# A change to a kernel

A Trainium2 kernel in Tile. Each change is traced through the code before it is run; then its result is given, and at the end why.

## The inputs

The reference program's inputs, by name, type and shape:

~~~text
L0_attn_x: float32 [32, 256, 128]
L0_attn_norm_gamma: float32 [128]
L0_attn_norm_beta: float32 [128]
L0_attn_in_w: float32 [128, 768]
L0_attn_in_b: float32 [768]
L0_attn_conv_w: float32 [256, 1, 3]
L0_attn_conv_b: float32 [256]
L0_attn_A_log: float32 [256, 64]
L0_attn_B_p: float32 [256, 64]
L0_attn_C_p: float32 [256, 64]
L0_attn_D_p: float32 [256]
L0_attn_out_w: float32 [256, 128]
L0_attn_out_b: float32 [128]
L0_ffn_gate_w: float32 [16, 128]
L0_ffn_Wg: float32 [16, 256, 128]
L0_ffn_Wu: float32 [16, 256, 128]
L0_ffn_Wd: float32 [16, 128, 256]
L0_ffn_Ws_g: float32 [256, 128]
L0_ffn_Ws_u: float32 [256, 128]
L0_ffn_Ws_d: float32 [128, 256]
L1_attn_qkv_w: float32 [128, 384]
L1_attn_qkv_b: float32 [384]
L1_attn_gate_w: float32 [128, 128]
L1_attn_gate_b: float32 [128]
L1_attn_ln_g: float32 [128]
L1_attn_ln_b: float32 [128]
L1_ffn_gate_w: float32 [128, 8]
L1_ffn_gate_b: float32 [8]
L1_ffn_w1: float32 [8, 128, 512]
L1_ffn_b1: float32 [8, 512]
L1_ffn_w2: float32 [8, 512, 128]
L1_ffn_b2: float32 [8, 128]
L1_ffn_ws1: float32 [128, 512]
L1_ffn_bs1: float32 [512]
L1_ffn_ws2: float32 [512, 128]
L1_ffn_bs2: float32 [128]
L2_attn_W_dq: float32 [128, 32]
L2_attn_W_uq: float32 [32, 128]
L2_attn_W_dkv: float32 [128, 32]
L2_attn_W_uk: float32 [32, 128]
L2_attn_W_uv: float32 [32, 128]
L2_attn_W_o: float32 [128, 128]
L2_ffn_base_W: float32 [128, 128]
L2_ffn_base_b: float32 [128]
L2_ffn_shared_A: float32 [16, 128]
L2_ffn_shared_B: float32 [128, 16]
L2_ffn_routed_A: float32 [6, 16, 128]
L2_ffn_routed_B: float32 [6, 128, 16]
L2_ffn_router_W: float32 [6, 128]
L2_ffn_router_b: float32 [6]
L3_attn_W_in: float32 [128, 128]
L3_attn_b_in: float32 [128]
L3_attn_W_out: float32 [128, 128]
L3_attn_b_out: float32 [128]
L3_attn_decay: float32 []
L3_attn_mix: float32 []
L3_ffn_in_proj_w: float32 [384, 128]
L3_ffn_in_proj_b: float32 [384]
L3_ffn_out_proj_w: float32 [128, 128]
L3_ffn_out_proj_b: float32 [128]
L3_ffn_ln1_g: float32 [128]
L3_ffn_ln1_b: float32 [128]
L3_ffn_ln2_g: float32 [128]
L3_ffn_ln2_b: float32 [128]
L3_ffn_w_group: float32 [128, 4]
L3_ffn_b_group: float32 [4]
L3_ffn_w_expert: float32 [4, 128, 2]
L3_ffn_b_expert: float32 [4, 2]
L3_ffn_w1: float32 [8, 128, 256]
L3_ffn_b1: float32 [8, 256]
L3_ffn_w2: float32 [8, 256, 128]
L3_ffn_b2: float32 [8, 128]
~~~

## The kernel

This version passes the check below. Parts that the changes do not touch are left out, as marked.

~~~python
import itertools
from contextlib import ExitStack
import numpy as np
import concourse.bass as bass
import concourse.tile as tile
from concourse import mybir
from concourse.masks import make_identity
F32 = mybir.dt.float32
BF16 = mybir.dt.bfloat16
F32R = mybir.dt.float32r
AF = mybir.ActivationFunctionType
ALU = mybir.AluOpType
AX = mybir.AxisListType
PSUM = bass.MemoryType.PSUM
DRAM = bass.MemoryType.DRAM
P = 128
NB, SEQ, D = 32, 256, 128
NT = NB * SEQ // P
# ... lines 19 to 21 left out
class Ctx:
    def __init__(self, tc, ins, es):
        self.tc, self.nc, self.ins = tc, tc.nc, ins
        nc = self.nc
        self.cp = es.enter_context(tc.tile_pool(name="persist", bufs=1))
        cp = self.cp
        self.x = cp.tile([P, NT, D], F32, name="x_sb")
        self.ident = cp.tile([P, P], F32, name="ident")
# ... lines 30 to 32 left out
        self.norms = [Norm(self, cp, f"x{i}", True) for i in range(2)]
        self.count = 0
# ... lines 35 to 38 left out
    def pool(self, es, name, bufs=1, space=None):
        kw = {} if space is None else {"space": space}
        return es.enter_context(self.tc.tile_pool(name=name, bufs=bufs, **kw))
# ... lines 42 to 72 left out
        shape = list(t.shape)
        hi, mid, out = (pool.tile(shape, BF16, name=f"{n}_{name}") for n in ("hi", "mid", "rows"))
# ... lines 75 to 88 left out
        rows = self.split(pool, t, self.parts(pool, 3), name)
        nc.vector.tensor_copy(dst, rows.rearrange("p (n d) -> p n d", n=n))
    def norm(self, pool, tag, double=False):
        return Norm(self, pool, tag, double)
    def ln_stats(self, pool, src, tag, double=False):
        n = Norm(self, pool, tag, double)
        n.take(src, 0, NT)
        n.close(0, NT)
        return (n.mean, n.r, n.r2) if double else (n.mean, n.r)
    def normed(self, out, j, mean, r, src=None):
# ... lines 99 to 102 left out
    def transpose4(self, ps, xn):
        for i in range(4):
            self.nc.tensor.transpose(ps[:, i * P : (i + 1) * P], xn[:, i, :], self.ident)
# ... lines 106 to 136 left out
        for at in (0, half):
# ... lines 138 to 154 left out
    def to_channels(self, dst, pp, wk, stats, affine=None):
        nc = self.nc
        for blk in range(NBLK):
            xn = wk.tile([P, 4, D], F32, name="xn")
# ... lines 159 to 172 left out
        self.mean, self.dif, self.m2 = (
            pool.tile([P, NT], F32, name=f"{n}_{tag}") for n in ("mean", "dif", "m2")
        )
# ... lines 176 to 181 left out
    def take(self, src, lo, hi):
        for j in range(lo, hi):
            self.nc.vector.bn_stats(self.st[:, j, :], src[:, j, :])
    def close(self, lo, hi):
        for _ in self.steps(lo, hi):
            pass
# ... lines 188 to 190 left out
        mean, dif, m2 = (a[:, lo:hi] for a in (self.mean, self.dif, self.m2))
# ... lines 192 to 234 left out
class Slots:
    GROUP, WIDE, NE = 256, D + 2, 8
    ROOM = NT * P + GROUP
    def __init__(self, K, es, tag, ranks):
        self.K, self.tag, self.ranks = K, tag, ranks
        self.groups = ranks * NT * P // self.GROUP + self.NE
        self.count = self.NE * self.ROOM
        dram = K.pool(es, tag + "slots", 1, DRAM)
        self.rows = dram.tile([self.count, self.WIDE], F32, name=f"{tag}_rows")
        self.back = dram.tile([self.count + ranks * NT * P, D], F32, name=f"{tag}_back")
    def fill(self, pool):
# ... lines 246 to 250 left out
        rows = self.rows.rearrange("(c p n) w -> c p n w", p=P, n=n)
# ... lines 252 to 258 left out
    def begin(self, pool, most):
        nc = self.K.nc
        self.every = pool.tile([P, P], BF16, name="every")
        self.first = pool.tile([P, P], BF16, name="first")
        nc.gpsimd.memset(self.every, 1.0)
        nc.gpsimd.affine_select(
            out=self.first, in_=self.every, pattern=[[1, P]], compare_op=ALU.is_gt, fill=0.0,
            base=0, channel_multiplier=-1,
        )
        self.go_on = pool.tile([P, self.NE, most], F32, name="go_on")
        nc.gpsimd.memset(self.go_on, 1.0)
        nc.gpsimd.memset(self.go_on[:, :, 0:1], 0.0)
        self.seen = pool.tile([P, self.NE], F32, name="seen")
        self.floor = pool.tile([P, self.NE], F32, name="floor")
        for t in (self.seen, self.floor):
            nc.gpsimd.iota(
                t, pattern=[[self.ROOM, self.NE]], base=0, channel_multiplier=0,
                allow_small_or_imprecise_dtypes=True,
            )
        n = NT * P // self.GROUP
        self.steps = pool.tile([P, n], F32, name="steps")
        nc.gpsimd.iota(
            self.steps, pattern=[[self.GROUP, n]], base=0, channel_multiplier=0,
            allow_small_or_imprecise_dtypes=True,
        )
        self.number = pool.tile([1, self.groups], F32, name="number")
        nc.gpsimd.iota(
            self.number, pattern=[[1, self.groups]], base=0, channel_multiplier=0,
            allow_small_or_imprecise_dtypes=True,
        )
    def belongs(self, row, j, n, rank):
        self.K.nc.gpsimd.iota(
            row[:, j : j + n, D], pattern=[[P, n]], base=self.count + (rank * NT + j) * P,
            channel_multiplier=1, allow_small_or_imprecise_dtypes=True,
        )
    def places(self, pool, bank, picks, out):
        NE = self.NE
        nc = self.K.nc
        n, most = picks[0].shape[1], self.go_on.shape[2]
        def new(name, dtype=F32):
            return pool.tile([P, NE * most], dtype, name=name)[:, 0 : NE * n]
        taken = new("taken", BF16).rearrange("p (e n) -> p e n", e=NE)
        turned = [m.rearrange("p n e -> p e n") for m in picks]
        if len(picks) == 1:
            nc.vector.tensor_copy(taken, turned[0])
# ... lines 304 to 316 stand in the diff
        if n == most:
            nc.vector.tensor_tensor_scan(
                sums.rearrange("p e n -> p (e n)"), self.go_on.rearrange("p e n -> p (e n)"),
                total.rearrange("p e n -> p (e n)"), 0.0, ALU.mult, ALU.add,
            )
        else:
            for e in range(NE):
                nc.vector.tensor_tensor_scan(
                    sums[:, e, :], self.go_on[:, e, 0:n], total[:, e, :], 0.0, ALU.mult, ALU.add
                )
        slot = new("slot").rearrange("p (e n) -> p e n", e=NE)
        nc.vector.tensor_sub(slot, sums, total)
        nc.vector.tensor_add(slot, slot, before)
        yield
        nc.vector.tensor_add(slot, slot, self.seen.unsqueeze(2).to_broadcast([P, NE, n]))
        nc.vector.tensor_add(self.seen, self.seen, sums[:, :, n - 1])
# ... lines 333 to 342 left out
    def finish(self, pool, long, expert, start):
        NE, G, n = self.NE, self.GROUP, self.groups
        nc = self.K.nc
        most = NT * P // G
        count = pool.tile([P, NE], F32, name="count")
# ... lines 348 to 372 left out
        nc.vector.scalar_tensor_tensor(mine, mine, float(G), which, ALU.mult, ALU.add)
        nc.vector.tensor_scalar_min(start, mine, float(self.count - G))
    def free(self, key, ins):
        self.K.tc.declare_no_dep(ins, group=key, reason="rows that differ")
        self.K.tc.add_to_no_dep_group(key, ins)
    def send(self, slot, row):
        i = self.K.nc.gpsimd.indirect_dma_start(
            self.rows, bass.IndirectOffsetOnAxis(ap=slot, axis=0), row, None
        )
        self.free(self.tag + "send", i.ins)
    def result(self, place, row):
        i = self.K.nc.gpsimd.indirect_dma_start(
            self.back, bass.IndirectOffsetOnAxis(ap=place, axis=0), row, None
        )
        self.free(self.tag + "result", i.ins)
    def experts(self, w_all, expert, start, F, act):
        K, tag = self.K, self.tag
# ... lines 390 to 395 stand in the diff
            wp = K.pool(ps, tag + "gw", 3)
            pt = K.pool(ps, tag + "gt", 2, PSUM)
            ph = K.pool(ps, tag + "gh", 4, PSUM)
            po = K.pool(ps, tag + "go", 2, PSUM)
            state = {}
            def fetch(g):
                at = nc.sync.value_load(
                    start[0:1, g : g + 1], min_val=0, max_val=self.count - self.GROUP
                )
                xs = gp.tile([P, N, self.WIDE], F32, name="xs")
                nc.sync.dma_start(
                    xs, self.rows[bass.ds(at, self.GROUP)].rearrange("(n p) w -> p n w", p=P)
                )
# ... lines 409 to 420 stand in the diff
                xT = gp.tile([P, N * P], F32, name="xT")
                nc.vector.tensor_copy(xT, t)
                state[g] = [w, xs, place, b2, xT]
            def rise(g):
                w, xT = state[g][0], state[g][-1]
                h = wp.tile([P, FC, N * P], F32, name="h")
                for c in range(0, FC, 2):
                    hp = ph.tile([P, 2, N * P], F32, name="hp")
                    for i in range(2):
                        nc.tensor.matmul(
                            hp[:, i, :], w[:, (c + i) * P : (c + i + 1) * P], xT,
                            start=True, stop=True,
                        )
                    for i in range(2):
                        b1 = 2 * F + c + i
# ... lines 436 to 439 left out
            def fall(g):
                w, xs, place, b2, _, h = state.pop(g)
# ... lines 442 to 463 left out
    def results(self, pool, n, eight):
        back = self.back[self.count :].rearrange("(r j p) d -> r p j d", r=self.ranks, p=P)
        t = pool.tile([P, 8, D], F32, name="t")
        self.K.nc.sync.dma_start(t, back[n][:, eight : eight + 8, :])
        return t
def l0_attn(K):
    nc, ins = K.nc, K.ins
    DI, NS, KW = 256, 64, 384
    GC = 4
    with ExitStack() as es:
# ... lines 474 to 478 left out
        sp = K.pool(es, "a0", 1)
        wk = K.pool(es, "a0w", 2)
# ... lines 481 to 519 left out
        E = 16
# ... lines 521 to 578 left out
        norm = K.norm(sp, "a0", double=True)
# ... lines 580 to 601 left out
        py = K.pool(es, "a0py", 2, PSUM)
        pk = K.pool(es1, "a0pk", 1, PSUM)
        pt = K.pool(es1, "a0pt", 2, PSUM)
# ... lines 605 to 607 left out
            xn = xw.tile([P, 4, D], F32, name="xn")
# ... lines 609 to 698 left out
        def gate(c, blk):
            yt = yw.tile([P, 2, SEQ], F32, name="yt")
            nc.sync.dma_start(yt, y_d[c][:, 2 * blk : 2 * blk + 2, :])
            rhs = hT[:, 2 * blk : 2 * blk + 2, 1 : SEQ + 1]
            v = pg.tile([P, 512], F32, name="v")
            g = pg.tile([P, 512], F32, name="g")
            at = DI + c * P
            nc.tensor.matmul(v, in_w[:, at : at + P], rhs, start=True, stop=True)
            nc.tensor.matmul(g, in_w[:, at + DI : at + DI + P], rhs, start=True, stop=True)
            sv = gw.tile([P, 512], F32, name="sv")
            th = gw.tile([P, 2, SEQ], F32, name="th")
            nc.scalar.activation(sv, v, AF.Silu, bias=bias_v[:, c : c + 1])
            nc.scalar.activation(
                th.rearrange("p b t -> p (b t)"), g, AF.Tanh, bias=half_g[:, c : c + 1], scale=0.5
            )
            z = gw.tile([P, 512], F32, name="z")
            nc.vector.scalar_tensor_tensor(
                z.rearrange("p (b t) -> p b t", b=2), th, 1.0, yt[:, :, ::-1], ALU.add, ALU.mult
            )
            (nc.gpsimd if c else nc.vector).tensor_add(z, z, sv)
            return z
# ... lines 720 to 737 left out
        last = None
# ... lines 739 to 749 left out
def l0_ffn(K):
    nc, ins = K.nc, K.ins
    NE, CAP, F = 16, 32, 256
    ES = NE * CAP
    norm = K.norm_of_x
# ... lines 755 to 760 left out
        sp = K.pool(es, "f0", 1)
        gate_w = K.load(sp, "f0_gate_w")
# ... lines 763 to 766 left out
        nmr = sp.tile([P, NT], F32, name="nmr")
# ... lines 768 to 794 left out
        for slots in (K.slots1, K.slots3):
# ... lines 796 to 810 left out
            xn = xp.tile([P, NT, D], F32, name="xn")
# ... lines 812 to 827 left out
            def gate(blk):
                q = blk // 4
                if blk % 4 == 0:
                    logits[q] = pl.tile([P, 2, 8, NE], F32, name="lg")
                for i in range(4):
                    nc.tensor.matmul(
                        logits[q][:, i % 2, blk % 4 * 2 + i // 2, :],
                        turned[blk][:, i * P : (i + 1) * P], gate_w, start=True, stop=True,
                    )
# ... lines 837 to 857 left out
            def choose(q, s):
                vi = wk.tile([P, 2, CAP], F32, name="vi")
                iu = wk.tile([P, CAP], mybir.dt.uint32, name="iu")
                for k in range(CAP // 8):
                    m = vi[:, 1, 8 * k : 8 * k + 8]
                    nc.vector.max(m, s)
                    nc.vector.max_index(iu[:, 8 * k : 8 * k + 8], m, s)
                    if k < CAP // 8 - 1:
                        nxt = wk.tile([P, SEQ], F32, name="s")
                        nc.vector.match_replace(nxt, m, s, -1.0)
                        s = nxt
                nc.vector.tensor_copy(vi[:, 0, :], iu)
                bd = bds[q] = wk.tile([P, NE, CAP], BF16, name="bd")
                nc.vector.tensor_mul(
                    bd, vi[:, 0, :].unsqueeze(1).to_broadcast([P, NE, CAP]),
                    same_e.unsqueeze(2).to_broadcast([P, NE, CAP]),
                )
                return vi
# ... lines 876 to 928 left out
            def take(b, picks):
                xg = px.tile([P, ES], F32, name="xg")
                for h in range(2):
                    nc.tensor.matmul(
                        xg, xn[:, 2 * b + h, :], picks[h], start=h == 0, stop=h == 1
                    )
                nc.scalar.copy(
                    xs[:, :, b].rearrange("p g a s -> p g (a s)"),
                    xg.rearrange("p (g n) -> p g n", g=4),
                )
# ... lines 939 to 1005 left out
        norm = K.next_norm()
# ... lines 1007 to 1048 left out
def l1_attn(K):
    nc, ins = K.nc, K.ins
    with ExitStack() as es:
        sp = K.pool(es, "a1", 1)
        wk = K.pool(es, "a1w", 3)
        w = K.load(sp, "a1_w")
        wq, wkk, wv, wg = (w[:, i * D : (i + 1) * D] for i in range(4))
# ... lines 1056 to 1058 left out
        mean, r2 = K.norm_of_x.mean, K.norm_of_x.r2
# ... lines 1060 to 1069 left out
        with ExitStack() as ps:
# ... lines 1071 to 1073 left out
            for blk in range(NBLK):
                gp = pk.tile([P, 512], F32, name="gp")
# ... lines 1076 to 1081 left out
        with ExitStack() as ps:
            pq = K.pool(ps, "a1pq", 2, PSUM)
            pv = K.pool(ps, "a1pv", 2, PSUM)
            pa = K.pool(ps, "a1pa", 2, PSUM)
            po = K.pool(ps, "a1po", 2, PSUM)
            for blk in range(NBLK):
# ... lines 1088 to 1092 left out
                kb = kg[:, blk, :]
# ... lines 1094 to 1110 left out
                for b in range(2):
                    c = b * SEQ
                    at = pa.tile([P, 3, P], F32, name="at")
# ... lines 1114 to 1137 left out
def l1_ffn(K):
    nc, ins = K.nc, K.ins
    NE, F = 8, 512
    FC = F // P
    S = K.slots1
    with ExitStack() as es:
        sp = K.pool(es, "f1", 1)
        gate_w = K.load(sp, "f1_gate_w")
        gate_b = K.load(sp, "f1_gate_b")
        LONG = 2 * F + FC + D
        w_all = sp.tile([P, NE + 1, LONG], F32, name="w_all")
        for e in (NE, *range(NE)):
            nc.sync.dma_start(w_all[:, e, 0:F], ins["f1_w1"][e])
            nc.sync.dma_start(
                w_all[:, e, F : 2 * F].rearrange("p (c d) -> p c d", c=FC),
                ins["f1_w2"][e].rearrange("(c p) d -> p c d", p=P),
            )
# ... lines 1155 to 1161 stand in the diff
        S.begin(sp, NT)
        with ExitStack() as fs:
            fp = K.pool(fs, "f1a", 1)
            xnT = fp.tile([P, NBLK, 512], F32, name="xnT")
            row = fp.tile([P, NT, S.WIDE], F32, name="row")
            weight = fp.tile([P, 2, NT], F32, name="weight")
            cs = ExitStack()
            cp = K.pool(cs, "f1c", 1)
            with ExitStack() as bs:
                K.second_biases(K.pool(bs, "f1b", 1), w_all[0:3, :, 2 * F + FC :], "f1_b2")
# ... lines 1172 to 1178 left out
                t = ph.tile([P, 512], F32, name="hp")
# ... lines 1180 to 1210 left out
            for _ in S.places(cp, lambda: pl.tile([P, 2, 512], F32, name="lp"), picks, slots):
# ... lines 1212 to 1219 left out
            b2 = cp.tile([3, D], BF16, name="b2")
            nc.vector.tensor_copy(b2, w[0:3, 2 * F + FC :])
            for blk in range(NBLK):
                h = hw.tile([P, FC, 512], F32, name="h")
                for c in range(FC):
                    hp = ph.tile([P, 512], F32, name="hp")
# ... lines 1226 to 1228 left out
                    b1 = 2 * F + c
                    nc.scalar.activation(h[:, c, :], hp, AF.Gelu, bias=w[:, b1 : b1 + 1])
                o = po.tile([P, 4, D], F32, name="o")
                nc.tensor.matmul(
                    o, S.every[0:3, :], b2.unsqueeze(1).to_broadcast([3, 4, D]), start=True,
                    stop=False,
                )
                for i in range(4):
                    for c in range(FC):
                        nc.tensor.matmul(
                            o[:, i, :], h[:, c, i * P : (i + 1) * P],
                            w[:, F + c * D : F + c * D + D], start=False,
                            stop=i == 3 and c == FC - 1,
                        )
                xb = K.x[:, 4 * blk : 4 * blk + 4, :]
# ... lines 1244 to 1255 stand in the diff
LEAD = 15
FIRST = 2
RING = 4
TOP = 48
# ... lines 1260 to 1274 stand in the diff
        nc.gpsimd.memset(v[:, :, :, ONE : ONE + 1], 1.0)
    keys = [sp.tile([P, PAIRS, SEQ], F32R, name=f"k{i}") for i in range(RING)]
    qs = [sp.tile([P, PAIRS, SEQ], F32R, name=f"q{i}") for i in range(RING)]
    for k, q in zip(keys, qs):
# ... lines 1279 to 1284 left out
    if causal:
        H = P // 2
        pick = sp.tile([P, 2, P], BF16, name="pick")
        nc.vector.memset(pick, 0.0)
# ... lines 1289 to 1292 left out
        with ExitStack() as ts:
# ... lines 1294 to 1312 left out
                    out=t, in_=t, pattern=[[-1, SEQ]], compare_op=ALU.is_gt, fill=fill, base=H,
                    channel_multiplier=P,
                )
            for k, q in zip(keys, qs):
# ... lines 1317 to 1324 stand in the diff
        for n in range(2):
            nc.tensor.matmul(
                t.rearrange("p (n q) -> p n q", n=3)[:, 0:3:2, 64 * n : 64 * n + 64],
# ... lines 1328 to 1336 stand in the diff
        xT_of[b] = xp.tile([P, SEQ], F32, name="xT")
        nc.scalar.copy(xT_of[b], t)
        if bias is not None:
            y = dst[:, 2 * b : 2 * b + 2, :]
            nc.gpsimd.tensor_add(y, y, bias.unsqueeze(1).to_broadcast([P, 2, D]))
    def project(b):
        t = pm.tile([P, 2, SEQ], F32, name="m")
        for i, w in enumerate((wq, wk)):
            nc.tensor.matmul(t[:, i, :], w, xT_of[b], start=True, stop=True)
        for i, (bias, to) in enumerate(((qb, qs[b % RING]), (kb, keys[b % RING]))):
            half = [hp.tile([P, SEQ], F32R, name=f"half{n}") for n in range(2)]
            hi, lo = half
            if bias is None:
                nc.scalar.copy(hi, t[:, i, :])
                nc.vector.tensor_sub(lo, t[:, i, :], hi.bitcast(F32))
# ... lines 1352 to 1373 left out
    def highs(b, p, j):
        q, k = qs[b % RING], keys[b % RING]
        if j == 1:
            out_of["s"] = ps.tile([P, 2, 512], F32, name="s")
        s = out_of["s"]
        r = slice(64 * j, 64 * j + TOP)
        for h, (lo, hi) in enumerate(spans):
# ... lines 1381 to 1387 left out
    def maxima(b, p):
        if p == 0:
            tops[b] = wp.tile([P, 3 if causal else 2, 2, PAIRS], F32, name="top")
# ... lines 1391 to 1396 left out
    def halve(b):
# ... lines 1398 to 1401 left out
        high = wp.tile([P, 2, HEADS], F32R, name="high")
# ... lines 1403 to 1406 left out
    def lower(b):
# ... lines 1408 to 1415 left out
        for i in range(2):
            for j in range(2):
                r = i * HEADS + j * PAIRS
                at = 64 * j + TOP + i
# ... lines 1420 to 1438 left out
    def values(b, g, kh):
        if kh == 0 and g == 0:
            out_of[b] = xp.tile([P, 4, SEQ], F32, name="out")
        if kh == 0 and g % 2 == 0:
            out_of[b, 0] = pa.tile([P, 2, SEQ], F32, name="o")
# ... lines 1444 to 1459 left out
        on = on_of[b, h] = wp.tile([P, HEADS, HD], F32, name="on")
        nc.vector.reciprocal(rec, t[:, :, ONE])
        nc.vector.tensor_mul(on, t[:, :, 0:HD], rec.unsqueeze(2).to_broadcast([P, HEADS, HD]))
    def back(b, h):
        if h == 0:
            oT_of[b] = wp.tile([P, SEQ], F32, name="oT")
# ... lines 1466 to 1479 left out
    total = NB * PAIRS
    def step(t):
# ... lines 1482 to 1484 left out
        for j in range(2):
            both = [weights(b, p, j)] if now else []
            if a < total:
                both.append(highs(a // PAIRS, a % PAIRS, 1 - j))
            for _ in itertools.zip_longest(*both):
                pass
        if a < total:
            maxima(a // PAIRS, a % PAIRS)
        v = t - 2
        if 0 <= v < total:
            values(v // PAIRS, v % PAIRS // 2, v % 2)
        ahead, known = b + RING - 1, a // PAIRS - 1
        fetch = FIRST <= ahead < NB
        known = known if 0 <= known < NB else None
        before = b - 1 if 1 <= b <= NB else None
        if p == 0 and fetch:
            project(ahead)
        if a % PAIRS == 0 and known is not None:
# ... lines 1503 to 1508 stand in the diff
            back(before, 0)
        if p == 4 and fetch:
            contents(ahead)
        if p == 5 and before is not None:
            heads(before, 1)
        if p == 6 and before is not None:
            back(before, 1)
        if p == 7 and before is not None:
            join(before)
        if p == 7 and FIRST <= ahead + 1 < NB:
            turn(ahead + 1)
        if more:
            more(t, bank)
    def bank():
# ... lines 1523 to 1532 stand in the diff
def l2_attn(K):
    nc, ins = K.nc, K.ins
    DC = 32
    with ExitStack() as es:
        sp = K.pool(es, "a2", 1)
# ... lines 1538 to 1544 stand in the diff
            up = K.load(wp, "a2_up")
            down = K.load(wp, "a2_down", ins["a2_down"].rearrange("n r d -> r n d"), [DC, 2, D])
            t = pp.tile([P, 3, P], F32, name="t")
            for n, i in ((0, 0), (1, 1), (2, 1)):
                nc.tensor.matmul(
                    t[:, n, :], down[:, i, :], up[:, n * P : (n + 1) * P], start=True, stop=True
# ... lines 1551 to 1568 stand in the diff
    NR = R * (NE + 1)
    with ExitStack() as es:
        sp = K.pool(es, "f2", 1)
        wk = K.pool(es, "f2w", 3)
# ... lines 1573 to 1575 left out
        rw = K.load(sp, "f2_router_w")
        rb = K.load(sp, "f2_router_b")
        mean, r = K.ln_stats(sp, K.x, "f2")
        xnT = sp.tile([P, NBLK, 512], F32, name="xnT")
        gate = sp.tile([P, NT, NE], F32, name="gate")
        with ExitStack() as ps:
            pp = K.pool(ps, "f2pt", 2, PSUM)
            pl = K.pool(ps, "f2pl", 1, PSUM)
            K.to_channels(xnT, pp, wk, (mean, r))
# ... lines 1585 to 1597 left out
        nc.vector.tensor_reduce(den, gate, axis=AX.X, op=ALU.add)
# ... lines 1599 to 1604 left out
        with ExitStack() as ps:
# ... lines 1606 to 1608 left out
            for blk in range(NBLK):
                hp = ph.tile([P, 4, NR], F32, name="hp")
# ... lines 1611 to 1631 left out
                xb = K.x[:, 4 * blk : 4 * blk + 4, :]
                nc.vector.tensor_add(xb, xb, o)
def l3_attn(K):
    nc, ins = K.nc, K.ins
    with ExitStack() as es:
        sp = K.pool(es, "a3", 1)
        wk = K.pool(es, "a3w", 3)
# ... lines 1639 to 1643 left out
        mean, r = K.ln_stats(sp, K.x, "a3")
# ... lines 1645 to 1658 left out
        for blk in range(NBLK):
            xn = wk.tile([P, 4, D], F32, name="xn")
# ... lines 1661 to 1666 left out
            hp = ph.tile([P, 512], F32, name="hp")
# ... lines 1668 to 1671 left out
            st = wk.tile([P, 2, SEQ], F32, name="st")
            for b in range(2):
                nc.vector.tensor_tensor_scan(
                    st[:, b, :], decay, h[:, b, :], 0.0, ALU.mult, ALU.add
# ... lines 1676 to 1684 left out
                )
            xb = K.x[:, 4 * blk : 4 * blk + 4, :]
            nc.vector.tensor_add(xb, xb, o)
# ... lines 1688 to 1694 stand in the diff
        sp = K.pool(es, "f3", 1)
        row = sp.tile([P, NT, S.WIDE], F32, name="y")
        y = row[:, :, 0:D]
# ... lines 1698 to 1704 stand in the diff
        def spread(n, i):
# ... lines 1706 to 1721 stand in the diff
            cols = K.load(wp, "f3_cols")
            bo = K.load(wp, "f3_bo")
            gate_w = K.load(wp, "f3_gate_w")
            gate_b = K.load_bcast(wp, "f3_gate_b", NG + NE)
            qb, kb, bv = cols[:, 0:1], cols[:, 1:2], cols[:, 2:3]
            nc.vector.tensor_scalar_mul(wq, wq, HD**-0.5)
            nc.vector.tensor_scalar_mul(qb, qb, HD**-0.5)
            bias = wp.tile([P, D], F32, name="bias")
            with ExitStack() as bs:
# ... lines 1731 to 1734 left out
                nc.tensor.matmul(t, bvs, wo, start=True, stop=False)
                nc.tensor.matmul(t, K.ones, bo, start=False, stop=True)
                nc.vector.tensor_copy(bias, t)
            with ExitStack() as bs:
                K.second_biases(K.pool(bs, "f3b2", 1), b2, "f3_b2")
            S.belongs(row, 0, NT, 0)
            order = wp.tile([P, NG], F32, name="order")
            nc.gpsimd.iota(
# ... lines 1743 to 1799 stand in the diff
                yield
                nc.vector.tensor_tensor(
                    best, e, m.unsqueeze(2).to_broadcast([P, n, NG]), ALU.is_equal
                )
                yield
                nc.vector.tensor_mul(best, best, order.unsqueeze(1).to_broadcast([P, n, NG]))
                yield
                nc.vector.tensor_reduce(m, best, axis=AX.X, op=ALU.max)
                yield
                nc.vector.tensor_tensor(
# ... lines 1810 to 1818 stand in the diff
                )
                yield
# ... lines 1821 to 1833 stand in the diff
                nc.vector.tensor_mul(
                    pick[:, :, :, 1], best, later.unsqueeze(2).to_broadcast([P, n, NG])
                )
                nc.vector.scalar_tensor_tensor(low, low, 1.0, sum_g, ALU.add, ALU.mult)
                yield
# ... lines 1839 to 1875 stand in the diff
                nc.sync.dma_start(w_all[:, e, 0:F], ins["f3_w1"][e])
                nc.sync.dma_start(
                    w_all[:, e, F : 2 * F].rearrange("p (c d) -> p c d", c=FC),
                    ins["f3_w2"][e].rearrange("(c p) d -> p c d", p=P),
                )
# ... lines 1881 to 1887 stand in the diff
        dst = K.out.rearrange("(j p) d -> p j d", p=P)
        with ExitStack() as ps:
            ps.enter_context(K.tc.manual_schedule(engines={nc.scalar.engine, nc.vector.engine}))
            bp = K.pool(ps, "f3b", 4)
            last = first
            def join(i):
                t = S.results(bp, 0, i)
                nc.vector.tensor_add(y[:, i : i + 8, :], y[:, i : i + 8, :], t)
                last.take(y, i, i + 8)
            def close(lo, hi):
                last.close(lo, hi)
                nc.vector.scalar_tensor_tensor(
                    nmr[:, lo:hi], last.mean[:, lo:hi], -1.0, last.r[:, lo:hi], ALU.mult, ALU.mult
                )
                for j in range(lo, hi):
                    nc.scalar.activation(
                        y[:, j, :], y[:, j, :], AF.Identity, bias=nmr[:, j : j + 1],
                        scale=last.r[:, j : j + 1],
                    )
# ... lines 1907 to 1913 stand in the diff
                    for i in (16 * q, 16 * q + 8):
                        join(i)
                    close(16 * q, 16 * q + 16)
# ... lines 1917 to 1932 stand in the diff
            np.concatenate([np.asarray(v).reshape(-1, P).T for v in vs], axis=1)
        )
    def row(v):
        return np.asarray(v).reshape(1, -1)
    L = {"x": np.asarray(i["L0_attn_x"]).reshape(NB * SEQ, D)}
# ... lines 1938 to 2001 left out
    ins = {
        n: nc.dram_tensor(f"in_{n}", a.shape, mybir.dt.from_np(a.dtype), kind="ExternalInput").ap()
        for n, a in arrays.items()
    }
# ... lines 2006 to 2010 left out
~~~

## The check

Each version is built for the chip and then run in the instruction-level simulator with its race detector on. The run must end, and the outputs must be finite and agree with the reference within bounds. A version can fail by a data race, a semaphore race, a deadlock, NaN or inf, wrong values, a read of memory that it has not written, or a refusal by the build. The simulator fills memory that was never written with NaN and refuses most reads of bytes that still belong to an earlier tile. Tile gives a tile its slot at its first write; tiles of one tag take their slots in the order in which the code first writes them, while other ready work may be reordered; a deadlock over slots is found when the kernel is built. The race detector takes semaphore waits and drains, with what follows from them, as order. Queue order serves between TensorE's matmuls and transposes, except in the row-tile case below; on another engine it does not order a compute instruction's write after an earlier compute instruction's read, whatever the distance. It also counts as data races, when nothing orders them, two engines on one PSUM bank and 32-partition quadrant, reads included; two matmuls from different row tiles of one tiling mode into one bank and quadrant; and two Pool instructions in which different Q7 cores both read or both write the same 16 partitions, the cores being counted from each operand's start partition. A wait on an engine's compute instruction covers its earlier compute instructions. Most reads of SBUF or PSUM bytes last written under another tensor's name are refused, padding included.

## Change 1, to the kernel above

~~~diff
--- before.py
+++ after.py
@@ -304,13 +304,13 @@
         else:
             nc.vector.tensor_add(taken, *turned)
         yield
+        yield "PE"
         t = bank()
         before, total = (
             (t[:, i, 0 : NE * n] if len(t.shape) == 3 else t[:, i * NE * n : (i + 1) * NE * n])
             .rearrange("p (e n) -> p e n", e=NE)
             for i in range(2)
         )
-        yield "PE"
         nc.tensor.matmul(before, self.first, taken, start=True, stop=True)
         nc.tensor.matmul(total, self.every, taken, start=True, stop=True)
         sums = new("sums").rearrange("p (e n) -> p e n", e=NE)
@@ -390,6 +390,7 @@
         nc = K.nc
         N, FC = self.GROUP // P, F // P
         LONG = w_all.shape[2]
+        REST = 2 * F + FC
         flat = w_all.rearrange("p e l -> p (e l)")
         with ExitStack() as ps:
             gp = K.pool(ps, tag + "g", 4)
@@ -409,12 +410,12 @@
                 at = nc.vector.value_load(
                     expert[0:1, g : g + 1], min_val=0, max_val=(self.NE - 1) * LONG
                 )
-                w = wp.tile([P, LONG], F32, name="w")
-                nc.vector.tensor_copy(w, flat[:, bass.ds(at, LONG)])
+                w = wp.tile([P, REST], F32, name="w")
+                nc.vector.tensor_copy(w, flat[:, bass.ds(at, REST)])
+                b2 = gp.tile([3, D], BF16, name="b2")
+                nc.vector.tensor_copy(b2, flat[0:3, REST:][:, bass.ds(at, D)])
                 place = gp.tile([P, N], mybir.dt.uint32, name="place")
                 nc.vector.tensor_copy(place, xs[:, :, D])
-                b2 = gp.tile([3, D], BF16, name="b2")
-                nc.scalar.copy(b2, w[0:3, 2 * F + FC :])
                 t = pt.tile([P, N * P], F32, name="t")
                 for i in range(N):
                     nc.tensor.transpose(t[:, i * P : (i + 1) * P], xs[:, i, 0:D], K.ident)
@@ -1155,7 +1156,6 @@
         nc.sync.dma_start(
             w_all[:, :, 2 * F : 2 * F + FC], ins["f1_b1"].rearrange("p (e c) -> p e c", c=FC)
         )
-        nc.gpsimd.memset(w_all[:, :, 2 * F + FC :], 0.0)
         mean, r = K.ln_stats(sp, K.x, "f1")
         expert = sp.tile([1, S.groups], mybir.dt.int32, name="expert")
         start = sp.tile([1, S.groups], mybir.dt.int32, name="start")
@@ -1244,12 +1244,6 @@
                 nc.vector.tensor_add(xb, xb, o)
             cs.close()
         S.experts(w_all, expert, start, F, AF.Gelu)
-        with ExitStack() as ps:
-            bp = K.pool(ps, "f1b", 4)
-            for i in range(0, NT, 8):
-                for n in range(2):
-                    xb = K.x[:, i : i + 8, :]
-                    nc.vector.tensor_add(xb, xb, S.results(bp, n, i))
 HEADS, HD = 16, 8
 PAIRS = HEADS // 2
 ONE = HD
@@ -1260,15 +1254,6 @@
 def attention(K, es, tag, rows, wq, wk, wv, qb, kb, wo, bias, dst, causal, more=None):
     nc = K.nc
     sp = K.pool(es, tag + "s", 1)
-    xp = K.pool(es, tag + "x", 2)
-    hp = K.pool(es, tag + "h", 2)
-    wp = K.pool(es, tag + "w", 2)
-    ep = K.pool(es, tag + "e", 8)
-    dp = K.pool(es, tag + "d", 3, DRAM)
-    ps = K.pool(es, tag + "ps", 2, PSUM)
-    pt = K.pool(es, tag + "pt", 2, PSUM)
-    pa = K.pool(es, tag + "pa", 1, PSUM)
-    pm = K.pool(es, tag + "pm", 1, PSUM)
     val = [sp.tile([P, 2, HEADS, 32], F32, name=f"val{i}") for i in range(RING)]
     for v in val:
         nc.gpsimd.memset(v, 0.0)
@@ -1317,8 +1302,9 @@
                 for j in range(2):
                     at = H * j + 4 * HD
                     for to, t in ((q, below), (k, late)):
-                        nc.vector.tensor_copy(
-                            to[at : at + 2], t.unsqueeze(1).to_broadcast([2, PAIRS, SEQ])
+                        nc.sync.dma_start(
+                            to[at : at + 2].bitcast(F32),
+                            t.unsqueeze(1).to_broadcast([2, PAIRS, SEQ]),
                         )
     def cover(t, name, j):
         r = slice(64 * j, 64 * j + 64)
@@ -1328,9 +1314,19 @@
                 pick[r, n, :], hide[name][r], start=False, stop=n == 1,
             )
             yield
-    xT_of, tops, exps, out_of, on_of, oT_of = {}, {}, {}, {}, {}, {}
+    yield
+    xp = K.pool(es, tag + "x", 2)
+    hp = K.pool(es, tag + "h", 2)
+    wp = K.pool(es, tag + "w", 2)
+    ep = K.pool(es, tag + "e", 8)
+    dp = K.pool(es, tag + "d", 3, DRAM)
+    ps = K.pool(es, tag + "ps", 2, PSUM)
+    pt = K.pool(es, tag + "pt", 2, PSUM)
+    pa = K.pool(es, tag + "pa", 1, PSUM)
+    pm = K.pool(es, tag + "pm", 1, PSUM)
+    x_of, xT_of, tops, exps, out_of, on_of, oT_of = {}, {}, {}, {}, {}, {}, {}
     def turn(b):
-        x = rows(b)
+        x = x_of.pop(b)
         t = pm.tile([P, SEQ], F32, name="m")
         for h in range(2):
             nc.tensor.transpose(t[:, h * P : (h + 1) * P], x[:, h, :], K.ident)
@@ -1503,6 +1499,8 @@
             halve(known)
         if a % PAIRS == 1 and known is not None:
             lower(known)
+        if p == 3 and FIRST <= ahead + 1 < NB:
+            x_of[ahead + 1] = rows(ahead + 1)
         if p == 3 and before is not None:
             heads(before, 0)
         if p == 4 and before is not None:
@@ -1523,10 +1521,12 @@
         return pm.tile([P, 512], F32, name="m")
     with K.tc.manual_schedule(engines={nc.tensor.engine, nc.scalar.engine, nc.vector.engine}):
         for b in range(FIRST):
+            x_of[b] = rows(b)
+        for b in range(FIRST):
             turn(b)
             project(b)
             contents(b)
-        for t in range(-LEAD, total + PAIRS + (PAIRS if more else 0)):
+        for t in range(-LEAD, total + PAIRS):
             step(t)
         if more:
             more(None, bank)
@@ -1538,7 +1538,6 @@
         xw = K.pool(es, "a2x", 2)
         wo = K.load(sp, "a2_wo")
         w = sp.tile([P, 3, P], F32, name="wqkv")
-        mean, r = K.ln_stats(sp, K.x, "a2")
         with ExitStack() as ps:
             wp = K.pool(ps, "a2w", 1)
             pp = K.pool(ps, "a2p", 1, PSUM)
@@ -1551,18 +1550,41 @@
                 )
             nc.vector.tensor_scalar_mul(w[:, 0, :], t[:, 0, :], HD**-0.5)
             nc.vector.tensor_copy(w[:, 1:3, :], t[:, 1:3, :])
+        norm = K.norms[0]
+        rp = K.pool(es, "a2r", 3)
+        ready = [0]
+        def enter():
+            for lo in range(0, NT, 8):
+                xb = K.x[:, lo : lo + 8, :]
+                for n in range(2):
+                    nc.vector.tensor_add(xb, xb, K.slots1.results(rp, n, lo))
+                    yield
+                for j in range(lo, lo + 8, 2):
+                    norm.take(K.x, j, j + 2)
+                    yield
+                for _ in norm.steps(lo, lo + 8):
+                    yield
+                ready[0] = lo + 8
+        entering = enter()
         def rows(b):
+            while ready[0] < 2 * b + 2:
+                next(entering, None)
             xn = xw.tile([P, 2, D], F32, name="xn")
             for i in range(2):
                 j = 2 * b + i
                 nc.gpsimd.tensor_scalar(
-                    xn[:, i, :], K.x[:, j, :], mean[:, j : j + 1], r[:, j : j + 1],
+                    xn[:, i, :], K.x[:, j, :], norm.mean[:, j : j + 1], norm.r[:, j : j + 1],
                     ALU.subtract, ALU.mult,
                 )
             return xn
-        attention(
+        def more(t, bank):
+            for _ in range(2):
+                next(entering, None)
+        for _ in attention(
             K, es, "a2", rows, w[:, 0, :], w[:, 1, :], w[:, 2, :], None, None, wo, None, K.x, True,
-        )
+            more,
+        ):
+            pass
 def l2_ffn(K):
     nc, ins = K.nc, K.ins
     NE, R = 6, 16
@@ -1688,7 +1710,7 @@
 def l3_ffn(K):
     nc, ins = K.nc, K.ins
     NG, NE, F = 4, 8, 256
-    FC = F // P
+    FC, CHUNK = F // P, 8
     S = K.slots3
     LONG = 2 * F + FC + D
     with ExitStack() as es:
@@ -1698,7 +1720,7 @@
         b2 = sp.tile([3, NE, D], BF16, name="b2")
         expert = sp.tile([1, S.groups], mybir.dt.int32, name="expert")
         start = sp.tile([1, S.groups], mybir.dt.int32, name="start")
-        S.begin(sp, 16)
+        S.begin(sp, CHUNK)
         ln = K.load_bcast(sp, "f3_ln", 4 * D).rearrange("p (n d) -> p n d", n=4)
         first, after = K.norms
         nmr = sp.tile([P, NT], F32, name="nmr")
@@ -1706,16 +1728,6 @@
             return ln[:, i : i + 1, :].to_broadcast([P, n, D])
         with ExitStack() as ps:
             wp = K.pool(ps, "f3w", 1)
-            first.take(K.x, 0, NT)
-            first.close(0, NT)
-            mean, r = first.mean, first.r
-            def rows(b):
-                for j in (2 * b, 2 * b + 1):
-                    nc.gpsimd.tensor_scalar(
-                        y[:, j, :], K.x[:, j, :], mean[:, j : j + 1], r[:, j : j + 1],
-                        ALU.subtract, ALU.mult,
-                    )
-                return y[:, 2 * b : 2 * b + 2, :]
             qkv = K.load(wp, "f3_qkv")
             wq, wk, wv = qkv[:, 0:P], qkv[:, P : 2 * P], qkv[:, 2 * P :]
             wo = K.load(wp, "f3_wo")
@@ -1743,57 +1755,89 @@
                 order, pattern=[[-1, NG]], base=NG, channel_multiplier=0,
                 allow_small_or_imprecise_dtypes=True,
             )
-            lw = K.pool(ps, "f3lw", 2)
-            rw = K.pool(ps, "f3rw", 1)
-            def route(bank, lo, hi):
-                n = hi - lo
+            ready = [0]
+            def enter():
+                for lo in range(0, NT, CHUNK):
+                    for j in range(lo, lo + CHUNK, 2):
+                        first.take(K.x, j, j + 2)
+                        yield
+                    for _ in first.steps(lo, lo + CHUNK):
+                        yield
+                    ready[0] = lo + CHUNK
+            entering = enter()
+            def rows(b):
+                while ready[0] < 2 * b + 2:
+                    next(entering, None)
+                for j in (2 * b, 2 * b + 1):
+                    nc.gpsimd.tensor_scalar(
+                        y[:, j, :], K.x[:, j, :], first.mean[:, j : j + 1], first.r[:, j : j + 1],
+                        ALU.subtract, ALU.mult,
+                    )
+                return y[:, 2 * b : 2 * b + 2, :]
+            active, pairs, turned, logits, hold = [], [], [], {}, {}
+            def settle(lo):
+                hi = lo + CHUNK
+                e = nc.vector if hi == NT else nc.gpsimd
                 for _ in after.steps(lo, hi):
                     yield
-                nc.vector.scalar_tensor_tensor(
-                    nmr[:, lo:hi], after.mean[:, lo:hi], -1.0, after.r[:, lo:hi], ALU.mult, ALU.mult
-                )
-                yield
-                lge = rw.tile([P, 16, NG + NE], F32, name="lge")[:, 0:n, :]
-                for k in range(lo, hi, 4):
-                    four = y[:, k : k + 4, :]
-                    for j in range(k, k + 4):
-                        nc.scalar.activation(
-                            y[:, j, :], y[:, j, :], AF.Identity, bias=nmr[:, j : j + 1],
-                            scale=after.r[:, j : j + 1],
+                for j in range(lo, hi, 2):
+                    two = y[:, j : j + 2, :]
+                    for i in range(2):
+                        e.tensor_scalar(
+                            two[:, i, :], two[:, i, :], after.mean[:, j + i : j + i + 1],
+                            after.r[:, j + i : j + i + 1], ALU.subtract, ALU.mult,
                         )
-                        yield
-                    nc.gpsimd.tensor_mul(four, four, spread(4, 0))
-                    nc.gpsimd.tensor_add(four, four, spread(4, 1))
-                for k in range(lo, hi, 4):
-                    yield "PE"
-                    t = bank()
-                    K.transpose4(t, y[:, k : k + 4, :])
-                    yT = rw.tile([P, 512], F32, name="yT")
-                    nc.scalar.copy(yT, t)
-                    yield "PE"
-                    t = bank()[:, 0 : 4 * (NG + NE)].rearrange("p (n e) -> p n e", n=4)
-                    for i in range(4):
+                    e.tensor_mul(two, two, spread(2, 0))
+                    e.tensor_add(two, two, spread(2, 1))
+                    pairs.append(j)
+                    yield
+            def gate(bank):
+                count = [g for g in active if hold.get(g[1])][:1]
+                if not pairs and not turned and not count:
+                    return
+                t = bank()
+                new = pairs.pop(0) if pairs else None
+                old = turned.pop() if turned else None
+                out = t[:, SEQ : SEQ + 2 * (NG + NE)].rearrange("p (n e) -> p n e", n=2)
+                if new is not None:
+                    for i in range(2):
+                        nc.tensor.transpose(t[:, i * P : (i + 1) * P], y[:, new + i, :], K.ident)
+                if old:
+                    for i in range(2):
                         nc.tensor.matmul(
-                            t[:, i, :], yT[:, i * P : (i + 1) * P], gate_w, start=True, stop=True
+                            out[:, i, :], old[1][:, i * P : (i + 1) * P], gate_w, start=True,
+                            stop=True,
                         )
+                if new is not None:
+                    yT = lw.tile([P, SEQ], F32, name="yT")
+                    nc.scalar.copy(yT, t[:, 0:SEQ])
+                    turned.append((new, yT))
+                if old:
+                    lo, at = old[0] // CHUNK * CHUNK, old[0] % CHUNK
+                    if at == 0:
+                        logits[lo] = lw.tile([P, CHUNK, NG + NE], F32, name="lge")
                     nc.vector.tensor_add(
-                        lge[:, k - lo : k - lo + 4, :], t,
-                        gate_b.unsqueeze(1).to_broadcast([P, 4, NG + NE]),
+                        logits[lo][:, at : at + 2, :], out,
+                        gate_b.unsqueeze(1).to_broadcast([P, 2, NG + NE]),
                     )
-                yield
+                    if at == CHUNK - 2:
+                        active.append((choose(lo), lo))
+                for g in count:
+                    hold[g[1]] = t[:, 384:512]
+                    go(g)
+            def choose(lo):
+                n, hi = CHUNK, lo + CHUNK
+                lge = logits.pop(lo)
                 def new(name, *shape):
-                    full = rw.tile([P, 16, *shape], F32, name=name)
-                    return full[:, 0:n]
-                def one(name):
-                    return rw.tile([P, 16], F32, name=name)[:, 0:n]
+                    return rw.tile([P, n, *shape], F32, name=name)
                 lg, le = lge[:, :, 0:NG], lge[:, :, NG:]
-                m, e = one("m"), new("e", NG)
+                m, e = new("m"), new("e", NG)
                 nc.vector.tensor_reduce(m, lg, axis=AX.X, op=ALU.max)
                 yield
                 nc.vector.tensor_sub(e, lg, m.unsqueeze(2).to_broadcast([P, n, NG]))
                 nc.scalar.activation(e, e, AF.Exp)
                 yield
-                sum_g = one("sum_g")
+                sum_g = new("sum_g")
                 nc.vector.tensor_reduce(sum_g, e, axis=AX.X, op=ALU.add)
                 best = new("best", NG)
                 nc.vector.tensor_reduce(m, e, axis=AX.X, op=ALU.max)
@@ -1810,9 +1854,7 @@
                     best, best, m.unsqueeze(2).to_broadcast([P, n, NG]), ALU.is_equal
                 )
                 yield
-                both = rw.tile([P, 16 * NE], F32, name="sums")[:, 0 : n * NE].rearrange(
-                    "p (n e g) -> p n e g", e=2, g=NG
-                )
+                both = new("both", 2, NG)
                 nc.vector.tensor_mul(
                     both, le.rearrange("p n (g e) -> p n e g", e=2),
                     best.unsqueeze(2).to_broadcast([P, n, 2, NG]),
@@ -1821,13 +1863,13 @@
                 two = new("two", 2)
                 nc.vector.tensor_reduce(two, both, axis=AX.X, op=ALU.add)
                 yield
-                high, low = one("high"), one("low")
+                high, low = new("high"), new("low")
                 nc.vector.tensor_tensor(high, two[:, :, 0], two[:, :, 1], ALU.max)
                 nc.vector.tensor_tensor(low, two[:, :, 0], two[:, :, 1], ALU.min)
                 yield
                 nc.vector.tensor_sub(low, low, high)
                 nc.scalar.activation(low, low, AF.Exp)
-                later = m
+                later = new("later")
                 nc.vector.tensor_tensor(later, two[:, :, 1], two[:, :, 0], ALU.is_gt)
                 yield
                 pick = new("pick", NG, 2)
@@ -1839,37 +1881,51 @@
                 nc.vector.tensor_sub(pick[:, :, :, 0], best, pick[:, :, :, 1])
                 nc.vector.reciprocal(row[:, lo:hi, D + 1], low)
                 yield
-                slot = lw.tile([P, 16], mybir.dt.uint32, name="slot")[:, 0:n]
-                yield from S.places(rw, bank, [pick.rearrange("p n g e -> p n (g e)")], [slot])
+                slot = lw.tile([P, n], mybir.dt.uint32, name="slot")
+                yield from S.places(
+                    rw, lambda: hold.pop(lo), [pick.rearrange("p n g e -> p n (g e)")], [slot]
+                )
                 for j in range(lo, hi):
                     S.send(slot[:, j - lo : j - lo + 1], row[:, j, :])
-            work, held = [], [None]
-            cuts = [16, 32, 48, 56, 64]
+                    yield
+            def go(g):
+                before = [a for a in active if a[1] is not None][:1]
+                if hold.get(g[1]) is True or (g[1] is not None and g not in before):
+                    return
+                word = next(g[0], g)
+                if word is g:
+                    active.remove(g)
+                elif word == "PE":
+                    hold[g[1]] = True
             def more(t, bank):
                 if t is None:
-                    while work:
-                        if next(work[0], work) is work:
-                            work.pop(0)
+                    while active or pairs or turned:
+                        gate(bank)
+                        for g in list(active):
+                            go(g)
                     return
-                b, p = t // PAIRS - 2, t % PAIRS
-                if p == 0 and 0 <= b < NB:
+                b, p = t // PAIRS - 1, t % PAIRS
+                for _ in range(2):
+                    next(entering, None)
+                if p == 7 and 0 <= b < NB:
                     after.take(y, 2 * b, 2 * b + 2)
                     two = K.x[:, 2 * b : 2 * b + 2, :]
                     nc.gpsimd.tensor_add(two, two, spread(2, 3))
-                    if 2 * b + 2 in cuts:
-                        i = cuts.index(2 * b + 2)
-                        work.append(route(bank, cuts[i - 1] if i else 0, cuts[i]))
-                for _ in range(2):
-                    if work:
-                        if held[0] == "PE" and p not in (1, 2):
-                            return
-                        held[0] = next(work[0], work)
-                        if held[0] is work:
-                            held[0] = None
-                            work.pop(0)
-                        if held[0] == "PE":
-                            return
-            attention(K, ps, "f3", rows, wq, wk, wv, qb, kb, wo, bias, y, False, more)
+                    if (2 * b + 2) % CHUNK == 0:
+                        active.append((settle(2 * b + 2 - CHUNK), None))
+                if p == 1 or t >= NB * PAIRS:
+                    gate(bank)
+                for g in list(active):
+                    go(g)
+            run = attention(
+                K, ps, "f3", rows, wq, wk, wv, qb, kb, wo, bias, y, False, more
+            )
+            next(run)
+            yield
+            lw = K.pool(ps, "f3lw", 2)
+            rw = K.pool(ps, "f3rw", 1)
+            for _ in run:
+                pass
         with ExitStack() as ps:
             w_all = K.pool(ps, "f3wa", 1).tile([P, NE, LONG], F32, name="w_all")
             for e in range(NE):
@@ -1881,7 +1937,6 @@
             nc.sync.dma_start(
                 w_all[:, :, 2 * F : 2 * F + FC], ins["f3_b1"].rearrange("p (e c) -> p e c", c=FC)
             )
-            nc.gpsimd.memset(w_all[:, :, 2 * F + FC :], 0.0)
             nc.scalar.copy(w_all[0:3, :, 2 * F + FC :], b2)
             S.finish(K.pool(ps, "f3n", 1), LONG, expert, start)
             S.experts(w_all, expert, start, F, AF.Relu)
@@ -1907,7 +1962,7 @@
             def end(i):
                 s = slice(i, i + 4)
                 nc.vector.tensor_mul(y[:, s, :], y[:, s, :], spread(4, 2))
-                nc.vector.tensor_add(K.x[:, s, :], K.x[:, s, :], y[:, s, :])
+                nc.gpsimd.tensor_add(K.x[:, s, :], K.x[:, s, :], y[:, s, :])
                 nc.sync.dma_start(dst[:, s, :], K.x[:, s, :])
             for q in range(5):
                 if q < 4:
@@ -1917,16 +1972,19 @@
                 if q:
                     for i in range(16 * q - 16, 16 * q, 4):
                         end(i)
-STAGES = [l0_attn, l0_ffn, l1_attn, l1_ffn, l2_attn, l2_ffn, l3_attn, l3_ffn]
-def build(tc, ins, out, stages=None):
+def build(tc, ins, out):
     with ExitStack() as es:
         K = Ctx(tc, ins, es)
-        nc = K.nc
         K.out = out
         K.slots1 = Slots(K, es, "f1", 2)
         K.slots3 = Slots(K, es, "f3", 1)
-        for f in STAGES if stages is None else stages:
-            f(K)
+        for stage in (l0_attn, l0_ffn, l1_attn, l1_ffn, l2_attn, l2_ffn):
+            stage(K)
+        last = l3_ffn(K)
+        next(last)
+        l3_attn(K)
+        for _ in last:
+            pass
 def layout(i):
     def col(*vs):
         return np.ascontiguousarray(
~~~

### Trace

1. Diff in order.
 - `places`: `yield "PE"` now precedes `t = bank()`.
 - `experts`: `w` shrinks to REST, and `b2` is copied from `flat[0:3, REST:]` by VectorE.
 - `l1_ffn`: a memset of the bias tail and the closing result adds are removed.
 - `attention`: becomes a generator. Working pools open after a `yield`, mask rows are copied by DMA, and `rows` is issued at p == 3 into `x_of`.
 - `l2_attn`: adds the slot results and computes norms lazily in K.norms[0], with pool "a2r" of 3.
 - `l3_ffn`: CHUNK 8, `settle`/`gate`/`choose`/`go`, and a prologue before `l3_attn`. The second tail memset goes, and the last x add moves to Pool.
 - `build`: drives `l3_ffn` as a generator around `l3_attn`.

2. `places`. In `l1_ffn` the loop ignores words, so the reorder is neutral. For f3, CHUNK = 8 and NE = 8, so NE*n = 64. `hold[g[1]] = t[:, 384:512]` is 128 columns and 2-D, giving before = 0:64 and total = 64:128. No overrun. Since `S.begin(sp, CHUNK)` sets most = 8 = n, the single scan runs. `go_on[:, :, 0:1]` is 0, so each expert's run restarts. Closed.

3. `experts`. With F = 512 and FC = 4, REST = 1028 and LONG = 1156. At the largest start, 7*1156 = 8092, `b2` reads 8092+1028 to 8092+1156 = 9248, which is 8 whole experts. It is in bounds for NE+1 and for NE experts. In f3, REST = 514 and LONG = 642, and the end is 8*642, exact.

4. Who writes those bytes after the memset is gone? Partitions 0 to 2 of the tail are written by `K.second_biases(... w_all[0:3, :, 2 * F + FC :] ...)` in f1 and by `nc.scalar.copy(w_all[0:3, :, 2 * F + FC :], b2)` in f3. Partitions 3 to 127 of the tail stay unwritten. In `experts` the printed reader of all 128 partitions is `flat[:, bass.ds(at, REST)]`. It starts at an expert's base and stops before the tail. The dense path reads the tail as `w[0:3, ...]`. Does a later use reach past REST in `w`? `rise` uses columns up to 2F+c+i, at most 1027; most of `fall` is left out. Closed on the printed lines.

5. Mask rows by DMA. Destination `to[at : at + 2].bitcast(F32)` at partitions 32 and 96, shape [2, 8, 256]; the source is broadcast with step 0, and the Trainium skill's DMA page permits a repeated source. That page also says a cast needs GpSimd and that an F32R destination counts as one. The bitcast avoids this if the source is F32. The source dtype and its fill are in left-out lines, so rounding for F32R cannot be settled. The temporary's release depends on the DMA as an accessor.

6. Order of `rows` and `turn`. Before the loop, rows(0) and rows(1) fill the two `xn` slots, and turns 0 and 1 pop them. At t = -15, floor division gives b = -2, p = 1, ahead = 1. At p = 3 rows(2) runs, and at p = 7 turn(2). A middle trip, b = 10: rows(14), then turn(14). Last: ahead+1 = 31 at b = 27. Each pop has its entry, and at most two tiles live. No KeyError, no slot cycle.

7. `l2_attn` data. rows(0) loops until `ready[0]` is 8: two result adds, four `take` pairs, then steps. rows(4) needs 10, so the 8..16 chunk is finished first. rows(31) needs 64, so every chunk is added before it. Can `join(b)` add attention output to x before the statistics read it? join(b) follows turn(b), which follows rows(b), which follows that chunk's statistics, and the tile tracker orders the Pool read before the later add. `t` has 3 slots, each read right after its DMA. Closed.

8. Generator nesting. `next(last)` runs `l3_ffn` to its `yield`, after `next(run)` has opened only `f3s`. `l3_attn` opens and closes its pools on top, so pools stay last-in first-out. Nothing before that yield reads K.x: `first.take` sits in `enter`, first driven by `rows` after resumption. PSUM after resumption is ps 2*2 + pt 2 + pa 1 + pm 1 = 8 banks, and none of it is open during `l3_attn`.

9. Space during `l3_attn`. Now resident: x 32768, row 64*130*4 = 33280, val 4*4096 = 16384, keys and qs 8*8192 = 65536; that is 147968 bytes before norms, ln, b2 and weights, perhaps 165 KiB in all. `l3_attn` adds three-deep tags of 2 KiB each, 6 KiB per tag, some of them left out. Against about 208 KiB this is a live doubt, and the total cannot be formed.

10. `after.take`. At p = 7, b = t//8 - 1 matches `before`, and `join(before)` is issued earlier in the same step. The last is t = 263, b = 31, inside range(-15, 264). `settle` for 0..8 starts at b = 3, and its y tiles are complete. y is no longer read by `turn` for those batches.

11. `gate`. Transposes use columns 0:256, gate logits 256:280, and the held piece 384:512, all in one 2 KiB bank. Every matmul has start=True on columns of its own and none accumulates, so cleared bits do no harm. The scalar copy and vector add read one bank; Tile serializes two engines on the same bank of one tensor. `turned.pop()` precedes the append, so one yT waits and two slots suffice. The `pm` tag has one slot: does a generator keep it across a yield? Between `t = bank()` and the next `yield` lie both matmuls, the scan, `tensor_sub(slot, sums, total)` and `tensor_add(slot, slot, before)`. All PSUM reads are issued within `gate`'s own `go(g)`. Closed.

12. Single-slot `rw` tags with several `choose` generators. `go` advances a `choose` only if it is the first entry with a number, so two never interleave. Does the backlog overrun the two `lge` slots? A `choose` born at p = 1 reaches "PE" at its 15th yield, at p = 7, and is served at the next p = 1, step 16. A few yields and eight sends follow, ending near step 28, under the 32 steps of a chunk. lge's last read is around the eighth yield, while slot reuse comes about 40 steps after birth. Even several left-out yields do not turn this into a cycle.

13. Drain. At t = None the loop calls `gate` and then each `go`; a held entry gets its bank at the next `gate`, and pairs and turned shrink. It terminates, and all rows are sent before `S.finish`. `slot` in `lw` and "slot" in `rw` belong to different pools.

14. Pool work in `settle` uses SBUF operands only, starting at partition 0, so each Q7 core keeps its own partitions. The final `nc.gpsimd.tensor_add` on K.x is SBUF too, followed by a tracked DMA.

15. Weighing. No certain fault appears. The remaining doubts are space during `l3_attn` and the F32R mask rows, both resting on left-out lines. The riskiest new access is the held piece of the shared bank, closed by the PSUM reads preceding the next `yield`. The forecast is a pass, with a build refusal as the main alternative.

Verdict before the run: it passes the check (chance of passing: 70 in 100).

### Result

The version passed the check.

## Why change 1 passed

A near version deadlocked:

~~~text
DeadlockException: Deadlock detected!
Tile m_33546 (needed by I-33548, InstTensorReduce from kernel.py::1835) is waiting for a slot of tag 'm' (without tag= or offset=, a tile's tag is its name) of pool 'f3rw' (bufs=1); all of that tag's slots are held by m_33488.
If the tiles on a line above must be live at the same time, raise bufs= for their tag or give some of them another tag.
  line 2064, in kernel: with tile.TileContext(nc) as tc:
~~~

From that version to this one:

~~~diff
--- before.py
+++ after.py
@@ -1890,5 +1890,6 @@
                     yield
             def go(g):
-                if hold.get(g[1]) is True:
+                before = [a for a in active if a[1] is not None][:1]
+                if hold.get(g[1]) is True or (g[1] is not None and g not in before):
                     return
                 word = next(g[0], g)
@@ -1904,8 +1905,8 @@
                             go(g)
                     return
-                b, p = t // PAIRS - 2, t % PAIRS
+                b, p = t // PAIRS - 1, t % PAIRS
                 for _ in range(2):
                     next(entering, None)
-                if p == 0 and 0 <= b < NB:
+                if p == 7 and 0 <= b < NB:
                     after.take(y, 2 * b, 2 * b + 2)
                     two = K.x[:, 2 * b : 2 * b + 2, :]
~~~

The place most likely to break is pool `rw`, opened with `rw = K.pool(ps, "f3rw", 1)`. Each `choose` generator takes `m`, `e`, `best` and the rest from single slots, and several generators can be in `active`. This version advances a numbered one only if it is in `before = [a for a in active if a[1] is not None][:1]`. A younger `choose` therefore issues nothing until the elder has left the list.

The near version tested only `hold.get(g[1]) is True`, so both advanced. Its message names the outcome: `m_33546`, needed by a TensorReduce, waits while `m_33488` holds the only slot of tag `m`. Line 1835 is the first reduce into `m` in `choose`, and each `choose` takes one `m`, so these belong to two `choose` generators. Likely they interleaved near the end, where `t >= NB * PAIRS` calls `gate` every step and births come close. The message names no chunk, and `steps` is left out, so the exact trip is not pinned. The rule comes from the message: one slot cannot serve two tiles that must be live together.

The second hunk matters separately. With `t // PAIRS - 2` the last steps, 256 to 263, give b = 30, so batch 31 would never be taken or settled. Now t = 263 gives p = 7 and b = 31.

On a chip. No chip run of this version is shown, and a pass in the simulator leaves that open.

The trace in hindsight. The forecast was right. Step 12 decided it, naming the first-entry guard and the single-slot `rw` tags; step 10 closed the last batch.

Step 12's "under the 32 steps of a chunk" is false as a bound at the tail. Chunks settle 32 steps apart, at t = 231 and 263, but gates run every step from t = 256, so the last two births are likely under 32 apart. The guard, not the spacing, keeps them apart. The 15th yield, step 14 at p = 7 and service at step 16 recount correctly.

Step 15 ranked the held bank as riskiest; the near run shows the `rw` slots were.

The result settles the space doubt of step 9 and the F32R mask rows of step 5 for the build and simulator. Steps 4, 5, 9 and 12 rested partly on left-out lines.

To carry over. When generators that share single-slot tags are advanced by a common scheduler, check that only one can be between its first and last tile, especially in the tail where the pacing changes; check also that the last loop trip reaches the last batch.
